# Output phase: a new split of the residual add and the final add between GpSimd and VectorE

A Trainium2 kernel in raw Bass, reviewed for correctness before it was run.

## The reference

~~~python
import numpy as np
import jax
import jax.numpy as jnp
def _softmax(x, axis=-1):
    return jax.nn.softmax(x, axis=axis)
def _gelu(x):
    return jax.nn.gelu(x, approximate=True)
def _silu(x):
    return jax.nn.silu(x)
def _sigmoid(x):
    return jax.nn.sigmoid(x)
def _layernorm(x, axis=-1, eps=1e-05):
    m = jnp.mean(x, axis=axis, keepdims=True)
    v = jnp.var(x, axis=axis, keepdims=True)
    return (x - m) / jnp.sqrt(v + eps)
def _scatter_add(tgt, idx, src, axis=0):
    return tgt.at[idx].add(src)
def _segment_sum(src, seg, n):
    return jax.ops.segment_sum(src, seg, n)
kernel_name = 'mk_gnn_preln_d2_gnn_r64_a4eb6a'
def setup_inputs(seed: int=0):
    np.random.seed(seed)
    _w = jnp.asarray
    def _rec_inputs():
        import jax
        import jax.numpy as jnp
        _gk = jax.random.key(seed)
        x = -0.0005121 + 1.001 * jax.random.normal(jax.random.fold_in(_gk, 1), (100000, 64), jnp.float32)
        src = jax.random.randint(jax.random.fold_in(_gk, 2), (25000,), 0, 100000, jnp.int32)
        dst = jax.random.randint(jax.random.fold_in(_gk, 3), (25000,), 0, 100000, jnp.int32)
        _o = jnp.argsort(dst, stable=True)
        src = src[_o]
        dst = dst[_o]
        edge_attr_32 = 0.000216709 + 1.00012 * jax.random.normal(jax.random.fold_in(_gk, 12), (25000, 32), jnp.float32)
        edge_attr_64 = -9.77346e-05 + 0.999888 * jax.random.normal(jax.random.fold_in(_gk, 13), (25000, 64), jnp.float32)
        edge_weight = jax.random.uniform(jax.random.fold_in(_gk, 15), (25000,), jnp.float32, 0.0, 1.1)
        node_vec = jax.random.uniform(jax.random.fold_in(_gk, 16), (100000,), jnp.float32, 0.0, 1.09988)
        return (x, src, dst, edge_attr_32, edge_attr_64, edge_weight, node_vec)
    x, src, dst, edge_attr_32, edge_attr_64, edge_weight, node_vec = _rec_inputs()
    def _L0_gnn_setup():
        import jax, jax.numpy as jnp
        import numpy as np
        N_NODES = 50000
        N_EDGES = 12500
        D_NODE = 64
        D_EDGE = 32
        D_HID = 128
        def _mlp(x, W1, b1, W2, b2):
            return jax.nn.relu(x @ W1 + b1) @ W2 + b2
        key = jax.random.key(seed)
        ks = jax.random.split(key, 12)
        inp = {'nodes': jax.random.normal(ks[0], (N_NODES, D_NODE), dtype=jnp.float32), 'row': jax.random.randint(ks[1], (N_EDGES,), 0, N_NODES, dtype=jnp.int32), 'col': jax.random.randint(ks[2], (N_EDGES,), 0, N_NODES, dtype=jnp.int32), 'edge_features': jax.random.normal(ks[3], (N_EDGES, D_EDGE), dtype=jnp.float32)}
        d_in_msg = 2 * D_NODE + D_EDGE
        inp['mW1'] = jax.random.normal(ks[4], (d_in_msg, D_HID), dtype=jnp.float32) / np.sqrt(d_in_msg)
        inp['mb1'] = jnp.zeros((D_HID,), dtype=jnp.float32)
        inp['mW2'] = jax.random.normal(ks[5], (D_HID, D_NODE), dtype=jnp.float32) / np.sqrt(D_HID)
        inp['mb2'] = jnp.zeros((D_NODE,), dtype=jnp.float32)
        d_in_upd = 2 * D_NODE
        inp['uW1'] = jax.random.normal(ks[6], (d_in_upd, D_HID), dtype=jnp.float32) / np.sqrt(d_in_upd)
        inp['ub1'] = jnp.zeros((D_HID,), dtype=jnp.float32)
        inp['uW2'] = jax.random.normal(ks[7], (D_HID, D_NODE), dtype=jnp.float32) / np.sqrt(D_HID)
        inp['ub2'] = jnp.zeros((D_NODE,), dtype=jnp.float32)
        return inp
    _L0_gnn_all = _L0_gnn_setup()
    _L0_gnn_in = {k: v for k, v in _L0_gnn_all.items() if k in ('mW1', 'mb1', 'mW2', 'mb2', 'uW1', 'ub1', 'uW2', 'ub2')}
    del _L0_gnn_all
    def _L1_gnn_setup():
        import jax, jax.numpy as jnp
        import numpy as np
        EPS = 1e-05
        def weighted_bn(x, w, gamma, beta):
            wn = w / jnp.sum(w)
            mean = jnp.einsum('r,rd->d', wn, x)
            var = jnp.einsum('r,rd->d', wn, (x - mean) ** 2)
            return gamma * (x - mean) * jax.lax.rsqrt(var + EPS) + beta
        key = jax.random.key(seed)
        ks = jax.random.split(key, 8)
        N_ATOMS, N_EDGES = (50000, 12500)
        AF, BF = (64, 64)
        D_IN, D_OUT = (2 * AF + BF, 2 * AF)
        atom_in_fea = jax.random.normal(ks[0], (N_ATOMS, AF), jnp.float32)
        nbr_fea = jax.random.normal(ks[1], (N_EDGES, BF), jnp.float32)
        nbr_fea_idx = jax.random.randint(ks[2], (N_EDGES, 2), 0, N_ATOMS, jnp.int64)
        weights = jax.random.uniform(ks[3], (N_ATOMS,), jnp.float32) + 0.1
        edge_weights = jax.random.uniform(ks[4], (N_EDGES,), jnp.float32) + 0.1
        W = jax.random.normal(ks[5], (D_IN, D_OUT), jnp.float32) * (1.0 / np.sqrt(D_IN))
        b = jnp.zeros((D_OUT,), jnp.float32)
        g1 = jnp.ones((D_OUT,), jnp.float32)
        b1 = jnp.zeros((D_OUT,), jnp.float32)
        g2 = jnp.ones((AF,), jnp.float32)
        b2 = jnp.zeros((AF,), jnp.float32)
        return {'atom_in_fea': atom_in_fea, 'nbr_fea': nbr_fea, 'nbr_fea_idx': nbr_fea_idx, 'weights': weights, 'edge_weights': edge_weights, 'W': W, 'b': b, 'g1': g1, 'b1': b1, 'g2': g2, 'b2': b2}
    _L1_gnn_all = _L1_gnn_setup()
    _L1_gnn_in = {k: v for k, v in _L1_gnn_all.items() if k in ('W', 'b', 'g1', 'b1', 'g2', 'b2')}
    del _L1_gnn_all
    return {'x': x, 'src': src, 'dst': dst, 'edge_attr_32': edge_attr_32, 'edge_attr_64': edge_attr_64, 'edge_weight': edge_weight, 'node_vec': node_vec, 'L0_gnn_mW1': _L0_gnn_in['mW1'], 'L0_gnn_mb1': _L0_gnn_in['mb1'], 'L0_gnn_mW2': _L0_gnn_in['mW2'], 'L0_gnn_mb2': _L0_gnn_in['mb2'], 'L0_gnn_uW1': _L0_gnn_in['uW1'], 'L0_gnn_ub1': _L0_gnn_in['ub1'], 'L0_gnn_uW2': _L0_gnn_in['uW2'], 'L0_gnn_ub2': _L0_gnn_in['ub2'], 'L1_gnn_W': _L1_gnn_in['W'], 'L1_gnn_b': _L1_gnn_in['b'], 'L1_gnn_g1': _L1_gnn_in['g1'], 'L1_gnn_b1': _L1_gnn_in['b1'], 'L1_gnn_g2': _L1_gnn_in['g2'], 'L1_gnn_b2': _L1_gnn_in['b2']}
def reference(x, src, dst, edge_attr_32, edge_attr_64, edge_weight, node_vec, L0_gnn_mW1, L0_gnn_mb1, L0_gnn_mW2, L0_gnn_mb2, L0_gnn_uW1, L0_gnn_ub1, L0_gnn_uW2, L0_gnn_ub2, L1_gnn_W, L1_gnn_b, L1_gnn_g1, L1_gnn_b1, L1_gnn_g2, L1_gnn_b2):
    import jax
    import jax.numpy as jnp
    def _L0_gnn_ref(nodes, row, col, edge_features, mW1, mb1, mW2, mb2, uW1, ub1, uW2, ub2):
        import jax, jax.numpy as jnp
        import numpy as np
        N_NODES = 50000
        N_EDGES = 12500
        D_NODE = 64
        D_EDGE = 32
        D_HID = 128
        def _mlp(x, W1, b1, W2, b2):
            return jax.nn.relu(x @ W1 + b1) @ W2 + b2
        msg_in = jnp.concatenate([nodes[row], nodes[col], edge_features], axis=-1)
        messages = _mlp(msg_in, mW1, mb1, mW2, mb2)
        aggregated = jax.ops.segment_sum(messages, col, num_segments=nodes.shape[0])
        upd_in = jnp.concatenate([nodes, aggregated], axis=-1)
        return _mlp(upd_in, uW1, ub1, uW2, ub2)
    def _L1_gnn_ref(atom_in_fea, nbr_fea, nbr_fea_idx, weights, edge_weights, W, b, g1, b1, g2, b2):
        import jax, jax.numpy as jnp
        import numpy as np
        EPS = 1e-05
        def weighted_bn(x, w, gamma, beta):
            wn = w / jnp.sum(w)
            mean = jnp.einsum('r,rd->d', wn, x)
            var = jnp.einsum('r,rd->d', wn, (x - mean) ** 2)
            return gamma * (x - mean) * jax.lax.rsqrt(var + EPS) + beta
        N_atoms, AF = atom_in_fea.shape
        E = nbr_fea_idx.shape[0]
        atom_nbr_fea = atom_in_fea[nbr_fea_idx, :].reshape(E, 2 * AF)
        total = jnp.concatenate([atom_nbr_fea, nbr_fea], axis=-1)
        gated = weighted_bn(total @ W + b, edge_weights, g1, b1)
        nbr_filter, nbr_core = jnp.split(gated, 2, axis=-1)
        msg = jax.nn.sigmoid(nbr_filter) * jax.nn.softplus(nbr_core)
        nbr_sumed = jnp.zeros((N_atoms, AF), atom_in_fea.dtype).at[nbr_fea_idx[:, 0]].add(msg)
        nbr_sumed = weighted_bn(nbr_sumed, weights, g2, b2)
        return jax.nn.softplus(atom_in_fea + nbr_sumed)
    edge_index_t = jnp.stack([src, dst], axis=1)
    h = jnp.maximum(_layernorm(x, axis=-1), 0.0)
    x = x + _L0_gnn_ref(h, src, dst, edge_attr_32, L0_gnn_mW1, L0_gnn_mb1, L0_gnn_mW2, L0_gnn_mb2, L0_gnn_uW1, L0_gnn_ub1, L0_gnn_uW2, L0_gnn_ub2)
    h = jnp.maximum(_layernorm(x, axis=-1), 0.0)
    x = x + _L1_gnn_ref(h, edge_attr_64, edge_index_t, node_vec, edge_weight, L1_gnn_W, L1_gnn_b, L1_gnn_g1, L1_gnn_b1, L1_gnn_g2, L1_gnn_b2)
    return x
_drawn_inputs = setup_inputs
def setup_inputs(seed=0):
    import zlib
    import numpy as np
    out = dict(_drawn_inputs(seed))
    spreads = {'L0_gnn_mb1': (0.0, 0.585),
     'L0_gnn_mb2': (0.0, 0.375),
     'L0_gnn_ub1': (0.0, 0.1),
     'L0_gnn_ub2': (0.0, 0.1),
     'L1_gnn_b': (0.0, 0.8),
     'L1_gnn_g1': (1.0, 0.2),
     'L1_gnn_b1': (0.0, 0.8),
     'L1_gnn_g2': (1.0, 0.2),
     'L1_gnn_b2': (0.0, 0.1)}
    factors = {'edge_weight': 8.0, 'node_vec': 8.0}
    for name, (base, spread) in spreads.items():
        noise = np.random.default_rng([zlib.crc32(name.encode()), seed]).standard_normal(out[name].shape)
        drawn = base * np.exp(spread * noise) if base else spread * noise
        out[name] = jnp.asarray(drawn.astype(out[name].dtype))
    for name, factor in factors.items():
        out[name] = (out[name] * factor).astype(out[name].dtype)
    return out
~~~

## The kernel before

This version passed the check below.

Parts that the change does not touch are left out, as marked.

~~~python
from contextlib import ExitStack
import concourse.bass as bass
from concourse import mybir
F32 = mybir.dt.float32
I32 = mybir.dt.int32
BF16 = mybir.dt.bfloat16
ALU = mybir.AluOpType
ACT = mybir.ActivationFunctionType
X = mybir.AxisListType.X
P = 128
D = 64
H = 128
N = 100000
E = 25000
J = 16
CHUNK = P * J
CHUNKS = -(-N // CHUNK)
NP = CHUNKS * CHUNK
GT = 4
GROUP = GT * P
GROUPS = -(-E // GROUP)
EP = GROUPS * GROUP
TILES = GROUPS * GT
DUMP = NP
ROWS = NP + GROUP + (EP - E)
EPS = 1e-5
# ... lines 27 to 32 left out
def build(nc, x, gat, key_cols, key_src, key_dst, ea32_t, ea64_t, edge_w, edge_w_cols, node_w, weights, out):
    agg = nc.dram_tensor("agg_table", [ROWS, D], F32, kind="Internal").ap()
    ctab = nc.dram_tensor("centred_table", [NP, D], F32, kind="Internal").ap()
    nsum = nc.dram_tensor("nsum_table", [ROWS, D], F32, kind="Internal").ap()
    chunk_rows = lambda t, g: t[bass.ds(g * CHUNK, CHUNK), :].rearrange("(p j) d -> p j d", j=J)
    ctx = ExitStack()
    with ctx:
        def sb(name, shape, dt=F32):
            return ctx.enter_context(nc.sbuf_tensor(name, shape, dt))
        def sem(name):
            return ctx.enter_context(nc.semaphore(name))
        bank = [ctx.enter_context(nc.psum_tensor(f"bank{i}", [P, 512], F32)) for i in range(8)]
# ... lines 45 to 70 left out
        wsum_inv = sb("wsum_inv", [P, 2])
        m1 = sb("m1", [P, CHUNKS * J])
        r1 = sb("r1", [P, CHUNKS * J])
        s1 = sb("s1", [P, 2])
# ... lines 75 to 111 left out
        zeros = area(20)
        bcj = lambda ap: ap.rearrange("p (a o) -> p a o", o=1).to_broadcast([P, ap.shape[1], D])
        bcd = lambda ap: ap.rearrange("p (a d) -> p a d", a=1).to_broadcast([P, J, D])
        chain = [sem("dve_chain"), 0]
# ... lines 116 to 121 left out
        NLOADS = 18
        def setup_sync(sp):
            W = weights
# ... lines 125 to 140 left out
        def setup_gpsimd(pool):
            nc.gpsimd.memset(ident[:, :], 0.0).then_inc(s_cpool, 1)
            nc.gpsimd.memset(before[:, :], 1.0).then_inc(s_cpool, 1)
            nc.gpsimd.memset(ones[:, :], 1.0).then_inc(s_cpool, 1)
            pool.wait_ge(s_cpool, 3)
            nc.gpsimd.affine_select(out=ident[:, :], in_=ident[:, :], compare_op=ALU.not_equal, fill=1.0,
                                    base=0, pattern=[[-1, P]], channel_multiplier=1).then_inc(s_cpool, 1)
            nc.gpsimd.affine_select(out=before[:, :], in_=before[:, :], compare_op=ALU.is_gt, fill=0.0,
                                    base=GROUP - P, pattern=[[-1, GROUP]],
                                    channel_multiplier=1).then_inc(s_cpool, 1)
            nc.gpsimd.iota(dump_rows[:, :], pattern=[[P, GT]], base=DUMP,
                           channel_multiplier=1).then_inc(s_cpool, 1)
        def setup_vector(dve):
# ... lines 154 to 207 left out
        ZRING = 3
# ... lines 209 to 211 left out
        HALF = GT // 2 * P
        LEAD = 9
        CATCH = 6
        LAG = LEAD - CATCH
        STEADY = LEAD + CATCH
        ZPART = CHUNKS // (LEAD - 2)
# ... lines 218 to 275 left out
        def edges0_gpsimd(pool):
# ... lines 277 to 284 left out
            def scatter(b, g, pair):
# ... lines 286 to 289 left out
                for k in (2 * pair, 2 * pair + 1):
                    pool.indirect_dma_start(agg, bass.IndirectOffsetOnAxis(sidx[:, b, k:k + 1], 0),
                                            gtot[:, b, k, :], None, compute_op=ALU.add).then_inc(s_sc, 16)
            def lead(u, b, g):
                gather_start(u, b, g)
# ... lines 295 to 325 left out
        def edges0_vector(dve):
            ch = sem("p1_chain")
            chm = sem("p1_msg_chain")
            PER = 8
            def msg(b, g):
                dve.wait_ge(s_m2, g + 1)
                nc.vector.tensor_tensor(
                    gmsg[:, :, :], bank[2][:, 0:GT * D].rearrange("p (j d) -> p j d", d=D),
                    b_msg2[:, :].rearrange("p (a d) -> p a d", a=1).to_broadcast([P, GT, D]), ALU.add).then_inc(s_msg, 1)
                nc.vector.tensor_tensor(sidx_dst[:, bass.ds(g * GT, GT)], dumped[:, b, :],
                                        kcolf[:, 0, bass.ds(g * GT, GT)], ALU.max).then_inc(s_sidx, 1)
# ... lines 337 to 341 left out
            def group(u, b, g):
# ... lines 343 to 364 left out
                for j in range(GT):
                    n = P * (j % 2 + 1)
                    link(nc.vector.tensor_tensor_reduce(
                        out=same_out[:, 0:n], in0=same[:, b, j, 0:n], in1=before[:, GROUP - n:GROUP], scale=1.0,
                        scalar=0.0, op0=ALU.mult, op1=ALU.add, accum_out=cnt[:, 0, j:j + 1]))
                dve.wait_ge(s_std, g + 1)
                link(nc.vector.reciprocal(gst[:, 0, :], gst[:, 3, :]))
# ... lines 372 to 510 left out
        Q = J // 4
        LAST = CHUNKS - 1
        def periods(eng, period):
# ... lines 514 to 518 left out
            for g in range(CHUNKS - 3, CHUNKS):
                period(g // 2, g % 2, g)
        def has(g):
            return not known(g) or 0 <= g <= LAST
        def nodes0_sync(sp):
            def load_x(u, b, g):
# ... lines 525 to 529 left out
            def period(u, b, g):
                if has(g + 3):
                    load_x(None, 1 - b, g + 3)
                if has(g + 2):
                    load_a(None, b, g + 2)
                sp.wait_ge(s_nc1, 4 * (g + 1))
# ... lines 536 to 543 left out
        def nodes0_gpsimd(pool):
            def centre(b, g):
                pool.wait_ge(s_nm, g + 1)
                await_(pool, s_nh, g - 1)
                await_(pool, s_ncb, g - 1)
                nc.gpsimd.tensor_tensor(c0[b], xin[b], bcj(nst[:, 1 + b, :]), ALU.subtract).then_inc(s_nc, 1)
            def bias(b, g):
                pool.wait_ge(s_nc, g + 1)
                await_(pool, s_nc1, 4 * (g - 1))
                nc.gpsimd.tensor_tensor(c0b[b], c0[b], bcd(b_upd2[:, 0:D]), ALU.add).then_inc(s_ncb, 1)
            def period(u, b, g):
                if has(g + 2):
                    centre(b, g + 2)
                if has(g + 1):
                    bias(1 - b, g + 1)
            centre(0, 0)
# ... lines 560 to 562 left out
        def nodes0_vector(dve):
            cha = sem("p2_chain_sum")
            chb = sem("p2_chain_h")
            def mean(u, b, g):
# ... lines 567 to 570 left out
                await_(dve, s_nc, g - 1)
                nc.vector.tensor_scalar(m1[:, bass.ds(g * J, J)], nst[:, 0, :], 1.0 / D, None, ALU.mult)
                nc.vector.tensor_scalar(nst[:, 1 + b, :], nst[:, 0, :], 1.0 / D, None, ALU.mult).then_inc(s_nm, 1)
            def squares(g):
                dve.wait_ge(s_nsq, g + 1)
                nc.vector.reduce_sum(nst[:, 3, :], sq0, X).then_inc(s_nss, 1)
            def norm(b, g):
# ... lines 578 to 580 left out
                await_(dve, s_ntp, 4 * (g - 1))
                nc.vector.scalar_tensor_tensor(out=ha[b][:, :, 0:D], in0=c0[b], scalar=0.0, in1=bcj(nst[:, 5, :]),
                                               op0=ALU.max, op1=ALU.mult).then_inc(s_nh, 1)
            def update(u, b, g, q):
                o = bank[4 + q][:, 0:Q * (D + 1)].rearrange("p (j e) -> p j e", e=D + 1)
                dve.wait_ge(s_nm2, 4 * g + q + 1)
                if q == 0:
                    dve.wait_ge(s_ncb, g + 1)
                    await_(dve, s_nst[b], 16 * u)
                    await_(dve, s_nsq1, g - 1)
                means = m1[:, bass.ds(g * J + Q * q, Q)]
                nc.vector.scalar_tensor_tensor(
                    out=means, in0=o[:, :, D:D + 1].rearrange("p j o -> p (j o)"),
                    scalar=b_upd2[:, D:D + 1], in1=means, op0=ALU.add, op1=ALU.add)
                nc.vector.tensor_tensor(c1[b][:, Q * q:Q * q + Q, :], c0b[b][:, Q * q:Q * q + Q, :],
                                        o[:, :, 0:D], ALU.add).then_inc(s_nc1, 1)
            def variance(g):
                dve.wait_ge(s_nsq1, g + 1)
# ... lines 599 to 602 left out
            def period(u, b, g):
                if has(g + 1):
                    norm(1 - b, g + 1)
                update(u, b, g, 0)
                if has(g - 1):
                    variance(g - 1)
                update(u, b, g, 1)
                if has(g + 2):
                    squares(g + 2)
                update(u, b, g, 2)
                if has(g + 3):
                    mean(u + 1 + b, 1 - b, g + 3)
                if has(g - 1):
                    scale(g - 1)
                update(u, b, g, 3)
# ... lines 618 to 623 left out
            periods(dve, period)
            variance(LAST)
            scale(LAST)
        def nodes0_scalar(act):
            def squares(b, g):
# ... lines 629 to 648 left out
            def period(u, b, g):
                turned(g, 2)
                hidden(g, 1)
                if has(g - 1):
                    squares1(1 - b, g - 1)
                turned(g, 3)
                hidden(g, 2)
                if has(g + 2):
                    squares(b, g + 2)
                if has(g + 1):
                    turned(g + 1, 0)
                hidden(g, 3)
                if has(g - 1):
                    deviation1(g - 1)
                if has(g + 1):
                    turned(g + 1, 1)
                    hidden(g + 1, 0)
                if has(g + 2):
                    deviation(g + 2)
            squares(0, 0)
# ... lines 669 to 674 left out
            periods(act, period)
            squares1(0, LAST)
            deviation1(LAST)
        def nodes0_tensor(pe):
            def turn(b, g, q):
# ... lines 680 to 698 left out
            def period(u, b, g):
# ... lines 700 to 704 left out
                second(g, 1)
                if has(g + 1):
                    start(u + b, 1 - b, g + 1)
                    turn(1 - b, g + 1, 0)
                first(g, 3)
                second(g, 2)
                if has(g + 1):
                    turn(1 - b, g + 1, 1)
                    first(g + 1, 0)
# ... lines 714 to 773 left out
        def edges1_vector(dve):
            ch = sem("p3_chain")
            cht = sem("p3_sum_chain")
            PER = 6
            def sums(u, b, g):
# ... lines 779 to 782 left out
                nc.vector.tensor_tensor_reduce(out=same_out[:, :], in0=t, in1=ewr[:, b, :], scale=1.0,
                                               scalar=s1[:, 1 - b:2 - b], op0=ALU.mult, op1=ALU.add,
                                               accum_out=s1[:, b:b + 1]).then_inc(cht, 1)
                dve.wait_ge(cht, 2 * g + 1)
                nc.vector.tensor_tensor_reduce(out=ghid[:, :], in0=same_out[:, :], in1=t, scale=1.0,
                                               scalar=s2[:, 1 - b:2 - b], op0=ALU.mult, op1=ALU.add,
                                               accum_out=s2[:, b:b + 1]).then_inc(cht, 1)
                nc.vector.tensor_copy(big[:, bass.ds(g * GROUP, GROUP)], t).then_inc(s_es, 1)
            def group(u, b, g):
# ... lines 792 to 814 left out
                for j in range(GT):
                    n = P * (j + 1)
                    link(nc.vector.tensor_tensor_reduce(
                        out=same_out[:, 0:n], in0=same[:, 0, j, 0:n], in1=before[:, GROUP - n:GROUP], scale=1.0,
                        scalar=0.0, op0=ALU.mult, op1=ALU.add, accum_out=cnt[:, 0, j:j + 1]))
                link(nc.vector.scalar_tensor_tensor(out=cnt[:, 1, :], in0=cnt[:, 0, :], scalar=1.0,
                                                    in1=dump_f[:, :], op0=ALU.min, op1=ALU.mult))
# ... lines 822 to 933 left out
        def gates_gpsimd(pool):
            def scatter(b, g):
# ... lines 936 to 939 left out
                for k in range(GT):
                    pool.indirect_dma_start(nsum, bass.IndirectOffsetOnAxis(sidx[:, b, k:k + 1], 0),
                                            gtot[:, b, k, :], None, compute_op=ALU.add).then_inc(s_fsc, 16)
            pool.wait_ge(s_znsum, 16 * (CHUNKS + 1))
            scatter(0, 0)
# ... lines 945 to 949 left out
        def gates_vector(dve):
            ch = sem("p4_chain")
            PER = 3
            def group(u, b, g):
# ... lines 954 to 958 left out
                dve.wait_ge(s_fe, g + 1)
                link(nc.vector.tensor_scalar(one_f, exp_f, 1.0, None, ALU.add))
                link(nc.vector.reciprocal(sig_f, one_f))
                dve.wait_ge(s_fl, g + 1)
                link(nc.vector.scalar_tensor_tensor(out=soft_c, in0=halves[b][:, :, D:P], scalar=0.0, in1=log_c,
                                                    op0=ALU.max, op1=ALU.add))
                nc.vector.tensor_tensor(gmsg[:, :, :], soft_c, sig_f, ALU.mult).then_inc(s_fmsg, 1)
                dve.wait_ge(s_fi[b], 16 * (u + 1))
# ... lines 967 to 1054 left out
                ins.then_inc(s_fm, 1)
            turn(0, 0)
            turn(1, 1)
            group(0, 0, 0)
            group(0, 1, 1)
            with pe.Fori(1, GROUPS // 2 - 1) as u:
                for b in range(2):
                    group(u, b, u * 2 + b)
            for g in range(GROUPS - 3, GROUPS):
                group(g // 2, g % 2, g)
        RING = 4
        s_vx = [sem(f"s_vx{r}") for r in range(RING)]
        s_vprod = sem("s_vprod")
        s_vprod2 = sem("s_vprod2")
        s_vacc = sem("s_vacc")
        s_vsq = sem("s_vsq")
        s_vm = sem("s_vm")
        s_vdiag = sem("s_vdiag")
        s_vrow = sem("s_vrow")
        s_vvar = sem("s_vvar")
        s_vsd = sem("s_vsd")
        s_vcoef = sem("s_vcoef")
        s_vcolp = sem("s_vcolp")
        s_vcols = sem("s_vcols")
        vin = [area(r) for r in range(RING)]
        vsq = [area(8), area(9)]
        vprod = [area(10), area(11)]
        vacc = area(12)
        vdiag = area(13)
        vw = [nst[:, 0, :], nst[:, 1, :]]
        POOL_J = 11
        HJ = J // 2
        assert CHUNKS % RING == 1
        def ring_chunks(eng, chunk):
            for g in range(RING):
                chunk(0, g, g)
            with eng.Fori(1, CHUNKS // RING) as u:
                for r in range(RING):
                    chunk(u, r, u * RING + r)
            chunk(CHUNKS // RING, 0, LAST)
        def moments_sync(sp):
            def load(u, r, g):
                await_(sp, s_vsq, g - RING + 1)
                await_(sp, s_vprod, g - RING + 1)
                await_(sp, s_vprod2, g - RING + 1)
                sp.dma_start(vin[r], chunk_rows(nsum, g)).then_inc(s_vx[r], 16)
            sp.wait_ge(s_fg, GROUPS)
            sp.wait_ge(s_fsc, 64 * GROUPS)
            ring_chunks(sp, load)
        def moments_gpsimd(pool):
            def product(u, r, g):
                pool.wait_ge(s_vx[r], 16 * (u + 1))
                await_(pool, s_vacc, g - 1)
                pool.sem_inc(s_step, 1)
                nc.gpsimd.tensor_tensor(vprod[r % 2][:, 0:POOL_J, :], vin[r][:, 0:POOL_J, :],
                                        bcj(nw[:, bass.ds(g * J, POOL_J)]), ALU.mult).then_inc(s_vprod, 1)
            ring_chunks(pool, product)
        def moments_scalar(act):
            def square(u, r, g):
                act.wait_ge(s_vx[r], 16 * (u + 1))
                await_(act, s_vm, g - 1)
                nc.scalar.activation(vsq[r % 2], vin[r], ACT.Square)
                nc.scalar.copy(vw[r % 2], nw[:, bass.ds(g * J, J)]).then_inc(s_vsq, 1)
            ring_chunks(act, square)
            act.wait_ge(s_vvar, 1)
            nc.scalar.activation(row_tmp[:, 2, :], row_tmp[:, 1, :], ACT.Sqrt, bias=eps_col[:, :]).then_inc(s_vsd, 1)
        def moments_vector(dve):
            def product(u, r, g):
                dve.wait_ge(s_vx[r], 16 * (u + 1))
                await_(dve, s_vacc, g - 1)
                nc.vector.tensor_tensor(vprod[r % 2][:, POOL_J:J, :], vin[r][:, POOL_J:J, :],
                                        bcj(nw[:, bass.ds(g * J + POOL_J, J - POOL_J)]), ALU.mult).then_inc(s_vprod2, 1)
            def add(b, g):
                dve.wait_ge(s_vprod, g + 1)
                dve.wait_ge(s_vprod2, g + 1)
                await_(dve, s_vacc, g)
                nc.vector.tensor_tensor(vacc, vacc, vprod[b], ALU.add).then_inc(s_vacc, 1)
            def chunk(u, r, g):
                product(u, r, g)
                if not known(g) or g > 0:
                    add((r + 1) % 2, g - 1)
            ch = sem("p5_chain")
            k = [0]
            def link(ins):
                k[0] += 1
                ins.then_inc(ch, 1)
                dve.wait_ge(ch, k[0])
            link(nc.vector.memset(vacc, 0.0))
            ring_chunks(dve, chunk)
            add(0, LAST)
            dve.wait_ge(s_vm, CHUNKS)
            for h in range(2):
                ins = nc.vector.tensor_tensor(
                    vdiag[0:J, h * HJ:h * HJ + HJ, :], bank[h][0:J, :].rearrange("p (j d) -> p j d", d=D),
                    ident[0:J, h * HJ:h * HJ + HJ].rearrange("p (j o) -> p j o", o=1).to_broadcast([J, HJ, D]), ALU.mult)
            ins.then_inc(s_vdiag, 1)
            dve.wait_ge(s_vrow, 2)
            for i in range(2):
                link(nc.vector.reduce_sum(row_tmp[:, 2 + i, :], bank[2 + i][:, :].rearrange("p (j d) -> p d j", d=D), X))
                link(nc.vector.tensor_scalar(row_tmp[:, i, :], row_tmp[:, 2 + i, :], wsum_inv[:, 1:2], None, ALU.mult))
            link(nc.vector.tensor_tensor(row_tmp[:, 3, :], row_tmp[:, 0, :], row_tmp[:, 0, :], ALU.mult))
            link(nc.vector.tensor_tensor(row_tmp[:, 1, :], row_tmp[:, 1, :], row_tmp[:, 3, :], ALU.subtract))
            nc.vector.tensor_scalar(row_tmp[:, 1, :], row_tmp[:, 1, :], 0.0, None, ALU.max).then_inc(s_vvar, 1)
            dve.wait_ge(s_vsd, 1)
            link(nc.vector.reciprocal(row_tmp[:, 3, :], row_tmp[:, 2, :]))
            link(nc.vector.tensor_tensor(A2[:, 0, :], g2r[:, :], row_tmp[:, 3, :], ALU.mult))
            link(nc.vector.tensor_tensor(row_tmp[:, 1, :], A2[:, 0, :], row_tmp[:, 0, :], ALU.mult))
            link(nc.vector.tensor_tensor(B2[:, 0, :], b2r[:, :], row_tmp[:, 1, :], ALU.subtract))
            nc.vector.tensor_copy(A2[:, 1, :], A2[:, 0, :])
            nc.vector.tensor_copy(B2[:, 1, :], B2[:, 0, :]).then_inc(s_vcoef, 1)
            dve.wait_ge(s_vcolp, 1)
            for i in range(2):
                nc.vector.tensor_copy(coef[:, i:i + 1], bank[4 + i][:, 0:1]).then_inc(s_vcols, 1)
        def moments_tensor(pe):
            def weigh(u, r, g):
                pe.wait_ge(s_vsq, g + 1)
                for h in range(2):
                    ins = nc.tensor.matmul(bank[h][0:J, :], vw[r % 2],
                                           vsq[r % 2][:, h * HJ:h * HJ + HJ, :].rearrange("p j d -> p (j d)"),
                                           start=known(g) and g == 0, stop=known(g) and g == LAST)
                ins.then_inc(s_vm, 1)
            ring_chunks(pe, weigh)
            pe.wait_ge(s_ftot, GROUPS)
            pe.wait_ge(s_vacc, CHUNKS)
            for h in range(2):
                ins = nc.tensor.matmul(bank[2][:, :], ones[:, :],
                                       vacc[:, h * HJ:h * HJ + HJ, :].rearrange("p j d -> p (j d)"),
                                       start=h == 0, stop=h == 1)
            ins.then_inc(s_vrow, 1)
            pe.wait_ge(s_vdiag, 1)
            for h in range(2):
                ins = nc.tensor.matmul(bank[3][:, :], ones[0:J, :],
                                       vdiag[0:J, h * HJ:h * HJ + HJ, :].rearrange("p j d -> p (j d)"),
                                       start=h == 0, stop=h == 1)
            ins.then_inc(s_vrow, 1)
            pe.wait_ge(s_vcoef, 1)
            for i, c in enumerate((A2, B2)):
                ins = nc.tensor.transpose(bank[4 + i][:, 0:P], c[:, :, :].rearrange("p a d -> p (a d)"), ident[:, :])
            ins.then_inc(s_vcolp, 1)
        s_oc = [sem(f"s_oc{b}") for b in range(2)]
        s_on = [sem(f"s_on{b}") for b in range(2)]
        s_oturn = sem("s_oturn")
        s_oaff = sem("s_oaff")
        s_oback = sem("s_oback")
        s_oh = sem("s_oh")
        s_oz = sem("s_oz")
        s_oabs = sem("s_oabs")
        s_oexp = sem("s_oexp")
        s_olog = sem("s_olog")
        s_osp = sem("s_osp")
        s_ox1 = sem("s_ox1")
        s_oo = sem("s_oo")
        s_ost = [sem(f"s_ost{b}") for b in range(2)]
        cin = [area(0), area(1)]
        sin = [area(2), area(3)]
        aff = [area(4, (HJ, D)), area(5, (HJ, D))]
        oh = [area(6), area(7)]
        oz = [area(8), area(9)]
        oabs = area(10)
        oexp = area(11)
        ol = [area(12), area(13)]
        ox1 = [area(14), area(15)]
        osp = [area(16), area(17)]
        oo = [area(18), area(19)]
        half = lambda ap, q: ap[:, q * HJ:q * HJ + HJ, :]
        X1_DVE = 3
        s_ox1v = sem("s_ox1v")
        pairs = HJ // 2
        def output_sync(sp):
            def load_c(b, g):
                await_(sp, s_ox1, g - 1)
                await_(sp, s_ox1v, g - 1)
                await_(sp, s_oh, g - 1)
                sp.dma_start(cin[b], chunk_rows(ctab, g)).then_inc(s_oc[b], 16)
            def load_n(b, g):
                await_(sp, s_oturn, 2 * (g - 1))
                sp.dma_start(sin[b], chunk_rows(nsum, g)).then_inc(s_on[b], 16)
            def store(b, g):
                sp.wait_ge(s_oo, g + 1)
                sp.dma_start(chunk_rows(out, g), oo[b]).then_inc(s_ost[b], 16)
            def period(u, b, g):
                if has(g + 2):
                    load_c(b, g + 2)
                if has(g + 3):
                    load_n(1 - b, g + 3)
                if has(g - 1):
                    store(1 - b, g - 1)
            sp.wait_ge(s_vprod, CHUNKS)
            sp.wait_ge(s_vprod2, CHUNKS)
            sp.wait_ge(s_vm, CHUNKS)
            load_n(0, 0)
            load_n(1, 1)
            load_c(0, 0)
            load_c(1, 1)
            load_n(0, 2)
            periods(sp, period)
            store(0, LAST)
            sp.wait_ge(s_ost[0], 16 * (CHUNKS // 2 + 1))
            sp.wait_ge(s_ost[1], 16 * (CHUNKS // 2))
        def output_gpsimd(pool):
            def x1(u, b, g):
                pool.wait_ge(s_oc[b], 16 * (u + 1))
                await_(pool, s_oo, g - 1)
                pool.sem_inc(s_step, 1)
                nc.gpsimd.tensor_tensor(ox1[b][:, X1_DVE:J, :], cin[b][:, X1_DVE:J, :],
                                        bcj(m1[:, bass.ds(g * J + X1_DVE, J - X1_DVE)]), ALU.add).then_inc(s_ox1, 1)
            def total(u, b, g):
                pool.wait_ge(s_osp, g + 1)
                pool.wait_ge(s_ox1, g + 1)
                pool.wait_ge(s_ox1v, g + 1)
                await_(pool, s_ost[b], 16 * u)
                nc.gpsimd.tensor_tensor(oo[b], osp[b], ox1[b], ALU.add).then_inc(s_oo, 1)
            def period(u, b, g):
                x1(u, b, g)
                if has(g - 1):
                    total(u - 1 + b, 1 - b, g - 1)
            periods(pool, period)
            total(CHUNKS // 2, 0, LAST)
        def output_vector(dve):
            def h(u, b, g):
                dve.wait_ge(s_oc[b], 16 * (u + 1))
                await_(dve, s_oz, 2 * (g - 1))
                nc.vector.scalar_tensor_tensor(out=oh[b], in0=cin[b], scalar=0.0, in1=bcj(r1[:, bass.ds(g * J, J)]),
                                               op0=ALU.max, op1=ALU.mult).then_inc(s_oh, 1)
            def x1(u, b, g):
                dve.wait_ge(s_oc[b], 16 * (u + 1))
                await_(dve, s_oo, g - 1)
                nc.vector.tensor_tensor(ox1[b][:, 0:X1_DVE, :], cin[b][:, 0:X1_DVE, :],
                                        bcj(m1[:, bass.ds(g * J, X1_DVE)]), ALU.add).then_inc(s_ox1v, 1)
            def argument(b, g):
                for q in range(2):
                    dve.wait_ge(s_oback, 2 * g + q + 1)
                    if q == 0:
                        dve.wait_ge(s_oh, g + 1)
                        await_(dve, s_oabs, g - 1)
                        await_(dve, s_osp, g - 1)
                    nc.vector.tensor_tensor(half(oz[b], q), bank[2 + 2 * b + q][:, :].rearrange("p (j d) -> p j d", d=D),
                                            half(oh[b], q), ALU.add).then_inc(s_oz, 1)
            def softplus(b, g):
                dve.wait_ge(s_olog, g + 1)
                await_(dve, s_oo, g - 1)
                nc.vector.scalar_tensor_tensor(out=osp[b], in0=oz[b], scalar=0.0, in1=ol[b], op0=ALU.max,
                                               op1=ALU.add).then_inc(s_osp, 1)
            def period(u, b, g):
                if has(g - 1):
                    softplus(1 - b, g - 1)
                if has(g + 1):
                    h(u + b, 1 - b, g + 1)
                x1(u, b, g)
                if has(g + 1):
                    argument(1 - b, g + 1)
            h(0, 0, 0)
            argument(0, 0)
            periods(dve, period)
            softplus(0, LAST)
        def output_scalar(act):
            def affine(g, q):
                act.wait_ge(s_oturn, 2 * g + q + 1)
                await_(act, s_oback, 2 * (g - 1) + q + 1)
                nc.scalar.activation(aff[q].rearrange("p j d -> p (j d)"), bank[q][:, :], ACT.Identity,
                                     bias=coef[:, 1:2], scale=coef[:, 0:1]).then_inc(s_oaff, 1)
            def period(u, b, g):
                if has(g + 1):
                    affine(g + 1, 0)
                act.wait_ge(s_oz, 2 * (g + 1))
                await_(act, s_oexp, g)
                nc.scalar.activation(oabs, oz[b], ACT.Abs).then_inc(s_oabs, 1)
                if has(g + 1):
                    affine(g + 1, 1)
                act.wait_ge(s_oabs, g + 1)
                await_(act, s_olog, g)
                nc.scalar.activation(oexp, oabs, ACT.Exp, scale=-1.0).then_inc(s_oexp, 1)
                act.wait_ge(s_oexp, g + 1)
                await_(act, s_osp, g - 1)
                nc.scalar.activation(ol[b], oexp, ACT.Ln, bias=1.0).then_inc(s_olog, 1)
            nc.scalar.preload_act_table_set("natural_log_exp_and_others")
            act.wait_ge(s_vcols, 2)
            affine(0, 0)
            affine(0, 1)
            periods(act, period)
        def output_tensor(pe):
            def turn(u, b, g):
                pe.wait_ge(s_on[b], 16 * (u + 1))
                for q in range(2):
                    await_(pe, s_oaff, 2 * (g - 1) + q + 1)
                    for i in range(pairs):
                        j = q * HJ + 2 * i
                        ins = nc.tensor.transpose(bank[q][:, P * i:P * i + P],
                                                  sin[b][:, j:j + 2, :].rearrange("p a d -> p (a d)"), ident[:, :])
                    ins.then_inc(s_oturn, 1)
            def back(b, g, q):
                pe.wait_ge(s_oaff, 2 * g + q + 1)
                await_(pe, s_oz, 2 * (g - 2) + q + 1)
                for i in range(pairs):
                    ins = nc.tensor.transpose(bank[2 + 2 * b + q][:, P * i:P * i + P],
                                              aff[q][:, 2 * i:2 * i + 2, :].rearrange("p a d -> p (a d)"), ident[:, :])
                ins.then_inc(s_oback, 1)
            def period(u, b, g):
                if has(g + 1):
                    back(1 - b, g + 1, 0)
                    back(1 - b, g + 1, 1)
                if has(g + 2):
                    turn(u + 1, b, g + 2)
            turn(0, 0, 0)
            back(0, 0, 0)
            back(0, 0, 1)
            turn(0, 1, 1)
            periods(pe, period)
        with nc.Block() as block:
            @block.sync
            def _(sp):
                edges0_first(sp)
                setup_sync(sp)
                edges0_sync(sp)
                nodes0_sync(sp)
                edges1_sync(sp)
                gates_sync(sp)
                moments_sync(sp)
                output_sync(sp)
            @block.gpsimd
            def _(pool):
                setup_gpsimd(pool)
                edges0_gpsimd(pool)
                nodes0_gpsimd(pool)
                edges1_gpsimd(pool)
                gates_gpsimd(pool)
                moments_gpsimd(pool)
                output_gpsimd(pool)
            @block.vector
            def _(dve):
                setup_vector(dve)
                edges0_vector(dve)
                nodes0_vector(dve)
                edges1_vector(dve)
                norm1_vector(dve)
                gates_vector(dve)
                moments_vector(dve)
                output_vector(dve)
            @block.scalar
            def _(act):
                setup_scalar(act)
                edges0_scalar(act)
                nodes0_scalar(act)
                edges1_scalar(act)
                norm1_scalar(act)
                gates_scalar(act)
                moments_scalar(act)
                output_scalar(act)
            @block.tensor
            def _(pe):
                setup_tensor(pe)
                edges0_tensor(pe)
                nodes0_tensor(pe)
                edges1_tensor(pe)
                gates_tensor(pe)
                moments_tensor(pe)
                output_tensor(pe)
_WEIGHTS = {"mW1": "L0_gnn_mW1", "mb1": "L0_gnn_mb1", "mW2": "L0_gnn_mW2", "mb2": "L0_gnn_mb2",
            "uW1": "L0_gnn_uW1", "ub1": "L0_gnn_ub1", "uW2": "L0_gnn_uW2", "ub2": "L0_gnn_ub2",
            "W": "L1_gnn_W", "b": "L1_gnn_b", "g1": "L1_gnn_g1", "b1": "L1_gnn_b1", "g2": "L1_gnn_g2",
            "b2": "L1_gnn_b2"}
def kernel(**inputs):
    import numpy as np
    import concourse.bacc as bacc
    from concourse.bass_utils import run_bass_kernel_spmd
    a = {k: np.asarray(v) for k, v in inputs.items()}
    def padded(v, rows, fill=None):
        more = np.zeros((rows - v.shape[0],) + v.shape[1:], v.dtype)
        if fill is not None:
            more[:] = fill
        return np.concatenate([v, more])
    x = padded(a["x"], NP)
    pad_rows = np.arange(NP + GROUP, ROWS)
    key_src, key_dst = padded(a["src"], EP, pad_rows), padded(a["dst"], EP, pad_rows)
    cols = lambda v: np.ascontiguousarray(v.reshape(TILES, P).T)
    ends = [padded(a[k], EP).reshape(GROUPS, GT, P) for k in ("src", "dst")]
    arrays = {
        "x": x,
        "gat": np.ascontiguousarray(np.stack(ends, axis=-1).transpose(0, 2, 1, 3).reshape(GROUPS, P, 2 * GT)),
        "key_cols": np.ascontiguousarray(np.stack([cols(key_dst), cols(key_src)], axis=1)),
        "key_src": key_src,
        "key_dst": key_dst,
        "ea32_t": np.ascontiguousarray(padded(a["edge_attr_32"], EP).T),
        "ea64_t": np.ascontiguousarray(padded(a["edge_attr_64"], EP).T),
        "edge_w": padded(a["edge_weight"], EP),
        "edge_w_cols": cols(padded(a["edge_weight"], EP)),
        "node_w": np.ascontiguousarray(
            padded(a["node_vec"], NP).reshape(CHUNKS, P, J).transpose(1, 0, 2).reshape(P, CHUNKS * J)),
    }
    nc = bacc.Bacc("TRN2", target_bir_lowering=False, num_devices=1)
    def given(name, v):
        return nc.dram_tensor(name, v.shape, mybir.dt.from_np(v.dtype), kind="ExternalInput").ap()
    aps = {k: given(k, v) for k, v in arrays.items()}
    weights = {}
    for short, name in _WEIGHTS.items():
        arrays[f"w_{short}"] = np.ascontiguousarray(a[name])
        weights[short] = given(f"w_{short}", arrays[f"w_{short}"])
    out = nc.dram_tensor("out", [NP, D], F32, kind="ExternalOutput").ap()
    build(nc, **aps, weights=weights, out=out)
    r = run_bass_kernel_spmd(nc, [arrays], core_ids=[0])
    return r.results[0]["out"][:N]
~~~

## The change

In the last phase, the add `ox1 = cin + mean` was shared by GpSimd (13 of 16 rows per partition) and VectorE (3 rows), while GpSimd alone did the final add `oo = osp + ox1`. The change gives the whole first add to GpSimd and moves 3 rows of the final add to VectorE. A semaphore `s_oov` counts VectorE's share of the final add and replaces `s_ox1v`. VectorE places its share at the end of its period, after the work that feeds the other engines.

~~~diff
--- before.py
+++ after.py
@@ -1216,22 +1216,22 @@
         ox1 = [area(14), area(15)]
         osp = [area(16), area(17)]
         oo = [area(18), area(19)]
         half = lambda ap, q: ap[:, q * HJ:q * HJ + HJ, :]
-        X1_DVE = 3
-        s_ox1v = sem("s_ox1v")
+        OUT_DVE = 3
+        s_oov = sem("s_oov")
         pairs = HJ // 2
         def output_sync(sp):
             def load_c(b, g):
                 await_(sp, s_ox1, g - 1)
-                await_(sp, s_ox1v, g - 1)
                 await_(sp, s_oh, g - 1)
                 sp.dma_start(cin[b], chunk_rows(ctab, g)).then_inc(s_oc[b], 16)
             def load_n(b, g):
                 await_(sp, s_oturn, 2 * (g - 1))
                 sp.dma_start(sin[b], chunk_rows(nsum, g)).then_inc(s_on[b], 16)
             def store(b, g):
                 sp.wait_ge(s_oo, g + 1)
+                sp.wait_ge(s_oov, g + 1)
                 sp.dma_start(chunk_rows(out, g), oo[b]).then_inc(s_ost[b], 16)
             def period(u, b, g):
                 if has(g + 2):
                     load_c(b, g + 2)
@@ -1254,17 +1254,17 @@
         def output_gpsimd(pool):
             def x1(u, b, g):
                 pool.wait_ge(s_oc[b], 16 * (u + 1))
                 await_(pool, s_oo, g - 1)
+                await_(pool, s_oov, g - 1)
                 pool.sem_inc(s_step, 1)
-                nc.gpsimd.tensor_tensor(ox1[b][:, X1_DVE:J, :], cin[b][:, X1_DVE:J, :],
-                                        bcj(m1[:, bass.ds(g * J + X1_DVE, J - X1_DVE)]), ALU.add).then_inc(s_ox1, 1)
+                nc.gpsimd.tensor_tensor(ox1[b], cin[b], bcj(m1[:, bass.ds(g * J, J)]), ALU.add).then_inc(s_ox1, 1)
             def total(u, b, g):
                 pool.wait_ge(s_osp, g + 1)
                 pool.wait_ge(s_ox1, g + 1)
-                pool.wait_ge(s_ox1v, g + 1)
                 await_(pool, s_ost[b], 16 * u)
-                nc.gpsimd.tensor_tensor(oo[b], osp[b], ox1[b], ALU.add).then_inc(s_oo, 1)
+                nc.gpsimd.tensor_tensor(oo[b][:, OUT_DVE:J, :], osp[b][:, OUT_DVE:J, :], ox1[b][:, OUT_DVE:J, :],
+                                        ALU.add).then_inc(s_oo, 1)
             def period(u, b, g):
                 x1(u, b, g)
                 if has(g - 1):
                     total(u - 1 + b, 1 - b, g - 1)
@@ -1275,13 +1275,8 @@
                 dve.wait_ge(s_oc[b], 16 * (u + 1))
                 await_(dve, s_oz, 2 * (g - 1))
                 nc.vector.scalar_tensor_tensor(out=oh[b], in0=cin[b], scalar=0.0, in1=bcj(r1[:, bass.ds(g * J, J)]),
                                                op0=ALU.max, op1=ALU.mult).then_inc(s_oh, 1)
-            def x1(u, b, g):
-                dve.wait_ge(s_oc[b], 16 * (u + 1))
-                await_(dve, s_oo, g - 1)
-                nc.vector.tensor_tensor(ox1[b][:, 0:X1_DVE, :], cin[b][:, 0:X1_DVE, :],
-                                        bcj(m1[:, bass.ds(g * J, X1_DVE)]), ALU.add).then_inc(s_ox1v, 1)
             def argument(b, g):
                 for q in range(2):
                     dve.wait_ge(s_oback, 2 * g + q + 1)
                     if q == 0:
@@ -1292,22 +1287,30 @@
                                             half(oh[b], q), ALU.add).then_inc(s_oz, 1)
             def softplus(b, g):
                 dve.wait_ge(s_olog, g + 1)
                 await_(dve, s_oo, g - 1)
+                await_(dve, s_oov, g - 1)
                 nc.vector.scalar_tensor_tensor(out=osp[b], in0=oz[b], scalar=0.0, in1=ol[b], op0=ALU.max,
                                                op1=ALU.add).then_inc(s_osp, 1)
+            def total(u, b, g):
+                dve.wait_ge(s_osp, g + 1)
+                dve.wait_ge(s_ox1, g + 1)
+                await_(dve, s_ost[b], 16 * u)
+                nc.vector.tensor_tensor(oo[b][:, 0:OUT_DVE, :], osp[b][:, 0:OUT_DVE, :], ox1[b][:, 0:OUT_DVE, :],
+                                        ALU.add).then_inc(s_oov, 1)
             def period(u, b, g):
                 if has(g - 1):
                     softplus(1 - b, g - 1)
                 if has(g + 1):
                     h(u + b, 1 - b, g + 1)
-                x1(u, b, g)
-                if has(g + 1):
                     argument(1 - b, g + 1)
+                if has(g - 1):
+                    total(u - 1 + b, 1 - b, g - 1)
             h(0, 0, 0)
             argument(0, 0)
             periods(dve, period)
             softplus(0, LAST)
+            total(CHUNKS // 2, 0, LAST)
         def output_scalar(act):
             def affine(g, q):
                 act.wait_ge(s_oturn, 2 * g + q + 1)
                 await_(act, s_oback, 2 * (g - 1) + q + 1)
~~~

## The check

The check is the build for the chip, then a run in the instruction-level simulator with its race detector on. The run must end, and the outputs must be finite and agree with the reference within bounds. The ways it can end:

A. it passes
B. a data race: two accesses to the same memory (SBUF, PSUM or DRAM) that nothing orders, a PSUM bank conflict among them
C. a semaphore race: a wait that different increments can meet, or an increment or clear that is not ordered with a wait and can change what the wait sees
D. deadlock or hang: instructions wait on each other for ever, whether the build finds the cycle, the simulator stops, or the run times out
E. NaN or inf turns up in an output or on the way
F. wrong values: finite, but they differ from the reference by more than the check allows
G. a read of memory that was never written or still holds another tile's data, or an access out of bounds
H. the build refuses the kernel: no space, an operand or instruction that the hardware rules do not allow, or a check of the builder such as low-precision accumulation
I. the chip stops the program with an error

## The review, before the run

The geometry is CHUNKS = 49 and LAST = 48. Chunk g = 2u + b uses buffer b, so a buffer comes back two chunks later.

**`ox1[b]`** is the riskiest buffer, since it now has one writer and two readers on different engines.
- GpSimd `x1(g)` writes all 16 rows. GpSimd `total(g)` reads rows 3:16 and VectorE `total(g)` reads rows 0:3.
- Both readers wait `s_ox1 >= g + 1`.
- Before overwriting, `x1(g)` has `await_(pool, s_oo, g - 1)` and the added `await_(pool, s_oov, g - 1)`. Both totals of chunk g-2 are therefore done.

**`osp[b]`** is written by VectorE `softplus(g)` and read by both totals after `s_osp >= g + 1`. This covers VectorE's read of its own result, where program order alone would not be enough. Reuse waits on `s_oo` and `s_oov` at g - 1.

**`oo[b]`** has two writers on disjoint rows, 0:OUT_DVE and OUT_DVE:J.
- Both wait `s_ost[b] >= 16 * u`, which means the store of chunk g-2 has landed.
- `store` waits `s_oo >= g + 1` and `s_oov >= g + 1`.
- The store of chunk g cannot be issued until both writers have passed their `s_ost` waits. Its increments therefore cannot help satisfy those waits.

**`cin[b]`** is read only by GpSimd `x1` and VectorE `h`. `load_c` keeps its waits on `s_ox1` and `s_oh`, so dropping `s_ox1v` is right: VectorE's `x1` is gone. Both remaining consumers wait on `s_oc` before the next load into that buffer.

**Counts.**
- VectorE calls `total(u - 1 + b, 1 - b, g - 1)`. For b = 1 this is chunk 2u with index u. For b = 0 it is chunk 2(u-1)+1 with index u-1.
- Periods 1 to 48 give chunks 0 to 47, and the tail `total(CHUNKS // 2, 0, LAST)` gives chunk 48 with index 24.
- `s_oov` therefore reaches 49, as `s_oo` does, and store(48) waits for 49.
- The last total waits `s_ost[0] >= 384`, which is 24 even-chunk stores (0 to 46). The final SP waits, 400 and 384, still match 25 and 24 stores.
- In the first dynamic trip (u = 1, b = 0) the store wait is 0, which passes at once.

**Deadlock** is the place to trust least, because VectorE now waits on GpSimd's `x1` and on the output stores.
- VectorE period g runs softplus(g-1), h(g+1), argument(g+1), total(g-1).
- total(g-1) needs GpSimd x1(g-1), which needs VectorE total(g-3) from period g-2. It also needs store(g-3), issued in SP period g-2, which needs that same total.
- GpSimd x1(g) needs VectorE total(g-2) from VectorE period g-1. Before that total, VectorE runs h(g) and argument(g). These need load_c(g) from SP period g-2 and load_n(g) from SP period g-3.
- SP's load_c(g) needs x1(g-2), which needs total(g-4). Every edge goes back in period number or forward inside one engine's order.
- argument(g+1) needs PE back(g+1), hence affine(g+1, 1), which follows Abs(g) and argument(g). None of these depends on total(g-1).
- Start: x1(2) waits for total(0), at the end of VectorE period 1. Its inputs are load_c(2) from SP period 0 and the prologue's load_n(2), so it starts.

**Phase boundary.** x1(0) now also writes rows 0:3 of `area(14)`. It runs behind `s_oc[0]`, whose load follows SP's waits on `s_vprod`, `s_vprod2` and `s_vm` at CHUNKS. Rows 3:16 already relied on that order. The VectorE work left in moments uses areas 10 to 13 and small buffers. VectorE's first write to `oo` comes after softplus(0), behind ACT, PE and GpSimd work of this phase.

**Shapes and numerics.** `bcj(m1[:, bass.ds(g * J, J)])` has the same form as the `r1` operand in `h`. The `[P, 3, D]` slices agree, and all are F32 SBUF operands of full partition height. The sums are the same additions, and each output row is written exactly once. No PSUM operand goes to GpSimd.

**Names and resources.** No use of `s_ox1v` or `X1_DVE` remains in the changed phase. One semaphore replaces another, and no memory is added. The body of `await_` is not shown, but `await_(dve, s_nst[b], 16 * u)` already has the form used here.

A 94%, B 2%, C 1%, D 1%, E 0.3%, F 0.7%, G 0.3%, H 0.5%, I 0.2%.

Forecast: A.

## The result

The version passed the check.

## Why

The change moves work between two engines and replaces the semaphore `s_ox1v` with `s_oov`. It holds because each buffer that gained a reader or a writer also gained a wait. The version before passed as well. The slips described below were not run.

**`ox1[b]`, overwritten by GpSimd while VectorE may still read it.** `x1(g)` now writes all 16 rows, and VectorE's `total(g-2)` reads rows 0:3 of the same buffer.
- The added line `await_(pool, s_oov, g - 1)` makes GpSimd wait until chunks 0 to g-2 of VectorE's share are done.
- Without it nothing else shown would order the two. `s_oo` counts only GpSimd's own share. The load behind `s_oc[b]` waits for `h(g-2)`, which VectorE runs in period g-3, while `total(g-2)` runs in period g-1. The slip would have left a race.

**`oo[b]`, two writers and one store.** The writers use disjoint rows, `0:OUT_DVE` and `OUT_DVE:J`.
- The store waits for both: `sp.wait_ge(s_oo, g + 1)` and `sp.wait_ge(s_oov, g + 1)`. Without the second wait the DMA could read rows 0:3 while VectorE was still writing them.
- In the other direction, both writers wait on `s_ost[b]` at `16 * u`.

**`osp[b]`, written and read on VectorE.** In the tail, `softplus(0, LAST)` is followed directly by VectorE's `total(CHUNKS // 2, 0, LAST)`. The Trainium skill's page "VectorE: DVE Perf Modes" says that one Vector instruction after another does not by itself make a read of fresh data safe. The line `dve.wait_ge(s_osp, g + 1)` in `total` supplies the order. Reuse of the buffer is held by the waits on `s_oo` and `s_oov` in `softplus`.

**Counts.** `CHUNKS` is 49. Period 0 skips `total`, periods 1 to 48 do chunks 0 to 47, and the tail does chunk 48. `s_oov` ends at 49, which `store(0, LAST)` needs. The last VectorE total waits for 16 × 24 = 384 on `s_ost[0]`, which the stores of chunks 0, 2, …, 46 supply.

**Deadlock.** VectorE now waits on `s_ost` itself; before, it met the stores only through GpSimd's total and SP's queue order.
- In code order, `total(g-1)` stands last in VectorE period g. The store of g-3 stands last in SP period g-2, after `load_c` of g and `load_n` of g+1.
- That store needs VectorE's `total(g-3)`, two periods earlier.
- `load_c` of g needs `x1(g-2)`, which needs VectorE's `total(g-4)`.
- `load_n` of g+1 needs the transposes of g-1. These need `affine` of g-2, whose second half stands behind the Abs of g-3 and so behind `argument` of g-3 in VectorE period g-4.
- Each of these chains ends in work that VectorE did in an earlier period.
- Had `total(g)` been placed in period g, it would have waited for `softplus(g)` in period g+1 of its own queue, for ever.

**Dropped waits.** VectorE no longer reads `cin` in an `x1`, so reuse of `cin[b]` needs only the waits on `s_ox1` and `s_oh`.

The evidence does not settle which waits the race detector would have missed had they been absent; for example, `await_(dve, s_oov, g - 1)` in `softplus` concerns VectorE's own earlier read. The bodies of `await_`, `area` and most of `periods` are left out. No time is shown for either version.

## On a chip

No run on a chip is shown, and the pass says nothing about whether the new split is faster. The Trainium skill's page "SBUF — State Buffer" says that a VectorE instruction with two SBUF inputs contends with a GpSimd instruction that reads SBUF, and both shares of the final add are of those kinds. How much they overlap in time is not shown.

## The review in hindsight

The review forecast a pass and was right. The deciding step was its treatment of `ox1[b]` as a buffer with one writer and two readers on different engines, closed by "the added `await_(pool, s_oov, g - 1)`". Its counts for `s_oov` and `s_ost` are also correct.

One step in the deadlock part is thin. It says `total(g-1)` "also needs store(g-3), issued in SP period g-2, which needs that same total." SP issues `load_c` of g and `load_n` of g+1 before that store in the same period, so `total(g-1)` waits behind those too, as `h(g+1)` earlier in the same VectorE period already does through `load_c` of g+1. The review named `load_n` but did not follow its wait on `s_oturn` back through `affine`, and still concluded that "Every edge goes back in period number or forward inside one engine's order." The branch does end in VectorE period g-4, so the finding of no deadlock stands. The quoted sentence is too strong as written, because some edges join two engines within one period: `argument(g+1)` in VectorE period g needs `back` of g+1 from PE period g, which needs `affine` of g+1 from ScalarE period g. Those edges form no cycle.

## What to carry to other kernels

When part of an operation moves to another engine, list each buffer it reads and writes, and check that the next overwrite and the store wait on the new engine's semaphore as well as the old one's. Check that the waits dropped with the old split belong only to accesses that are gone. When an engine gains a wait on a DMA, follow everything the issuing queue must pass before that DMA, and check that each chain ends in work the waiting engine has already done. A read that directly follows its producer on VectorE needs a semaphore wait too.
